# A change to a kernel

A Trainium2 kernel in raw Bass. Each change is traced through the code before it is run; then its result is given, and at the end why.

## The inputs

From the reference program:

~~~python
kernel_name = 'mk_recurrent_d1_jaxref_r4_da2846'
_drawn_inputs = setup_inputs
def setup_inputs(seed: int=0):
    np.random.seed(seed)
    _w = jnp.asarray
    def _L0_attn_setup():
        import jax, jax.numpy as jnp
        import numpy as np
        D_IN = 512
        D_OUT = 512
        NUM_HEADS = 16
        HEAD_DIM = D_OUT // NUM_HEADS
        BLOCK_SIZE = 512
        BATCH = 4
        key = jax.random.key(seed)
        k_x, k_q, k_k, k_v, k_o = jax.random.split(key, 5)
        scale = 1.0 / np.sqrt(D_IN)
        return {'x': jax.random.normal(k_x, (BATCH, BLOCK_SIZE, D_IN), dtype=jnp.float32), 'Wq': jax.random.normal(k_q, (D_OUT, D_IN), dtype=jnp.float32) * scale, 'Wk': jax.random.normal(k_k, (D_OUT, D_IN), dtype=jnp.float32) * scale, 'Wv': jax.random.normal(k_v, (D_OUT, D_IN), dtype=jnp.float32) * scale, 'Wo': jax.random.normal(k_o, (D_OUT, D_OUT), dtype=jnp.float32) * scale}
    _L0_attn_in = _L0_attn_setup()
    def _L0_ffn_setup():
        import jax, jax.numpy as jnp
        import numpy as np
        B, S, D, H = (4, 512, 512, 2048)
        def fwht(x):
            orig_shape = x.shape
            n = orig_shape[-1]
            x = x.reshape(-1, n)
            h = 1
            while h < n:
                xb = x.reshape(-1, n // (2 * h), 2, h)
                a = xb[:, :, 0, :]
                b = xb[:, :, 1, :]
                x = jnp.stack([a + b, a - b], axis=2).reshape(-1, n)
                h *= 2
            scale = jnp.asarray(1.0 / np.sqrt(n), dtype=x.dtype)
            return (x * scale).reshape(orig_shape)
        key = jax.random.key(seed)
        kx, k1, k2, k3 = jax.random.split(key, 4)
        x = jax.random.normal(kx, (B, S, D), dtype=jnp.float32)
        W1 = jax.random.normal(k1, (H, D), dtype=jnp.float32) * (1.0 / np.sqrt(D))
        W2 = jax.random.normal(k2, (D, H), dtype=jnp.float32) * (1.0 / np.sqrt(H))
        W3 = jax.random.normal(k3, (H, D), dtype=jnp.float32) * (1.0 / np.sqrt(D))
        return {'x': x, 'W1': W1, 'W2': W2, 'W3': W3}
    _L0_ffn_in = _L0_ffn_setup()
    _d = {'L0_attn_x': _L0_attn_in['x'], 'L0_attn_Wq': _L0_attn_in['Wq'], 'L0_attn_Wk': _L0_attn_in['Wk'], 'L0_attn_Wv': _L0_attn_in['Wv'], 'L0_attn_Wo': _L0_attn_in['Wo'], 'L0_ffn_W1': _L0_ffn_in['W1'], 'L0_ffn_W2': _L0_ffn_in['W2'], 'L0_ffn_W3': _L0_ffn_in['W3']}
    _x0 = _d['L0_attn_x']
    _d['L0_attn_x'] = jax.random.normal(jax.random.fold_in(jax.random.key(seed), 1), (2, 1024, 512), dtype=_x0.dtype)
    del _x0
    return _d
def setup_inputs(seed=0):
    import zlib
    import numpy as np
    out = dict(_drawn_inputs(seed))
    spreads = {}
    factors = {}
    for name, (base, spread) in spreads.items():
        noise = np.random.default_rng([zlib.crc32(name.encode()), seed]).standard_normal(out[name].shape)
        drawn = base * np.exp(spread * noise) if base else spread * noise
        out[name] = jnp.asarray(drawn.astype(out[name].dtype))
    for name, factor in factors.items():
        out[name] = (out[name] * factor).astype(out[name].dtype)
    return out
~~~

## The kernel

This version passes the check below. Parts that the changes do not touch are left out, as marked.

~~~python
import concourse.bass as bass
from concourse import mybir
from contextlib import ExitStack
import itertools
F32 = mybir.dt.float32
F32R = mybir.dt.float32r
F16 = mybir.dt.float16
BF16 = mybir.dt.bfloat16
ALU = mybir.AluOpType
ACT = mybir.ActivationFunctionType
AX = mybir.AxisListType
P = 128
B, S, D = 2, 1024, 512
HID = 2048
NH, DH = 16, 32
KT = D // P
JT = HID // P
NT = S // P
W = 512
NC = S // W
TPC = W // P
SCALE = float(DH) ** -0.5
# ... lines 23 to 33 left out
NS = len(STEPS)
# ... lines 35 to 42 left out
MT_AT = 7
# ... lines 44 to 48 left out
SQUARES_AT, W13_AT = 5, 2
# ... lines 50 to 59 left out
FFN_SHARE = [4, 5, 4, 3, 5, 3, 4, 4, 4, 3, 5, 4]
X_PARTS = [(0, 1), (1, 2), (2, 3), (3, 4), (4, 6), (6, 8)]
# ... lines 62 to 68 stand in the diff
NORM_AT = [(1, 0), (2, 0)]
FFN_ALL = NH * GROUPS * GMM
# ... lines 71 to 76 left out
def ffn_slot(i):
    return next(g for g in range(-1, SLOTS + DRAIN) if ffn_upto(g) > i)
def build(nc, x, wq, wk, wv, wo, w1w3, w2, hadamard, out):
    qk_parts = nc.dram_tensor("qk_parts", [4, D, S], F32R, kind="Internal").ap()
    w2b_dram = nc.dram_tensor("w2_butterflied", [JT, P, D], F32, kind="Internal").ap()
    g_dram = nc.dram_tensor("w2_transformed", [2, P, JT, D], F32R, kind="Internal").ap()
    ctx = ExitStack()
    with ctx:
        def sb(name, shape, dt, stack=ctx):
            return stack.enter_context(nc.sbuf_tensor(name, shape, dt))
        def bank(name, banks=1):
            return ctx.enter_context(nc.psum_tensor(name, [P, banks, W], F32))
        def sem(name):
            return ctx.enter_context(nc.semaphore(name))
        ident = sb("ident", [P, P], F32)
        had_r = sb("had_r", [P, P], F32R)
        v_scale = sb("v_scale", [P, D], F32)
        v_unscale = sb("v_unscale", [P, KT], F32)
        causal = sb("causal", [P, S], BF16)
        with ExitStack() as r:
            wv_raw = sb("wv_raw", [P, KT, D], F32, r)
# ... lines 98 to 104 stand in the diff
        w13_ssq = sb("w13_ssq", [P, JT], F32)
        w13_pow, w13_scale, w13_half, w13_unscale = (
            sb(n, [P, JT], F32) for n in ("w13_pow", "w13_scale", "w13_half", "w13_unscale"))
        with ExitStack() as r:
            hidden = sb("hidden", [P, JT, S], F32, r)
        w_hi = [sb(f"w{m}_hi", [P, KT, D], F32R) for m in range(3)]
        w_lo = [sb(f"w{m}_lo", [P, KT, D], F32R) for m in range(3)]
        wht_in = [sb(f"wht_in{i}", [P, JT, P], F32) for i in range(2)]
        with ExitStack() as r:
            xb = sb("xb", [P, NT, D], F32, r)
        with ExitStack() as r:
            qk_st = [sb(f"qk_st{i}", [P, 2, S], F32R, r) for i in (1, 2)]
        wo_hi = sb("wo_hi", [P, KT, D], F32R)
        wo_lo = sb("wo_lo", [P, KT, D], F32R)
        with ExitStack() as r:
            widths = [min(W, (c + 1) * W - k * P) for c, k in STEPS]
# ... lines 121 to 126 left out
            w13_hi0 = sb("w13_hi0", [P, 2, D], F16, r)
            w13_lo0 = sb("w13_lo0", [P, 2, D], F16, r)
# ... lines 129 to 132 left out
            qk_lo3 = sb("qk_lo3", [P, W], F32R, r)
            sb("room_before_x", [P, 2 * D - 2 * NT - 3 * P - W], F32, r)
# ... lines 135 to 141 left out
            w13_hi = [w13_hi0, sb("w13_hi1", [P, 2, D], F16, r)]
            w13_lo = [w13_lo0, sb("w13_lo1", [P, 2, D], F16, r)]
            expd = [*stage, sb("expd3", [P, W], F32, r)]
            scan = sb("scan", [P, 2, D], F32, r)
# ... lines 146 to 162 left out
        M = bank("m", 2)
        X = bank("xs")
        O = bank("o")
        const_ready = sem("const_ready")
        had_in = sem("had_in")
        phase_done = sem("phase_done")
        x_loaded = [sem(f"x_loaded{i}") for i in range(len(X_PARTS))]
        weight_in = [sem(f"weight_in{i}") for i in range(5)]
        w2_in = [sem(f"w2_in{i}") for i in range(5)]
        split_hi, split_lo = sem("split_hi"), sem("split_lo")
        stats_done, mv_done, var_done, sqrt_done, newton = (
            sem(n) for n in ("stats_done", "mv_done", "var_done", "sqrt_done", "newton"))
        xn_done, xt_ps, xt_hi_done, xt_lo_done = (
            sem(n) for n in ("xn_done", "xt_ps", "xt_hi_done", "xt_lo_done"))
        proj_ps, proj_hi_done, proj_lo_done = (sem(n) for n in ("proj_ps", "proj_hi_done", "proj_lo_done"))
        wv_in, wv_abs, bound_ps, v_scale_step, unscale_ps, unscale_done = (
            sem(n) for n in ("wv_in", "wv_abs", "bound_ps", "v_scale_step", "unscale_ps", "unscale_done"))
        wv_scaled, wv_hi_done, wv_lo_done = sem("wv_scaled"), sem("wv_hi_done"), sem("wv_lo_done")
        wo_in, wo_hi_done, wo_lo_done = sem("wo_in"), sem("wo_hi_done"), sem("wo_lo_done")
        qk_stored = [sem(f"qk_stored{i}") for i in range(NB)]
        wht_loaded = [sem(f"wht_loaded{i}") for i in range(2)]
        wht_step, wht_stored = sem("wht_step"), sem("wht_stored")
        ones_ready, ssq_ready = sem("ones_ready"), sem("ssq_ready")
        stack_in = [sem(f"stack_in{i}") for i in range(3)]
        max_ps, max_done, mt_ps, m_hi_done, m_lo_done, m_in = (
            sem(n) for n in ("max_ps", "max_done", "mt_ps", "m_hi_done", "m_lo_done", "m_in"))
        scores_ps, exp_done, mask_done, p_hi_done, p_lo_done, pv_done = (
            sem(n) for n in ("scores_ps", "exp_done", "mask_done", "p_hi_done", "p_lo_done", "pv_done"))
        max_begun, mask_begun = sem("max_begun"), sem("mask_begun")
# ... lines 192 to 198 stand in the diff
        ct_ps, ct_hi_done, ct_lo_done, attn_ps, attn_done = (
            sem(n) for n in ("ct_ps", "ct_hi_done", "ct_lo_done", "attn_ps", "attn_done"))
        w2_hi, w2_lo = ([v[:].rearrange("p k c -> p (k c)")[:, i * D:(i + 1) * D] for i in range(2)]
                        for v in (h_hi[1], h_lo[1]))
        had_ready, w2_hi_done, w2_lo_done = sem("had_ready"), sem("w2_hi_done"), sem("w2_lo_done")
        had_ps, g_hi_done, g_lo_done, g_stored = (
            sem(n) for n in ("had_ps", "g_hi_done", "g_lo_done", "g_stored"))
        g_in = [sem(f"g_in{i}") for i in range(2)]
        h_hi_done = [sem(f"h_hi_done{i}") for i in range(2)]
        h_lo_done = [sem(f"h_lo_done{i}") for i in range(2)]
        h_used = [sem(f"h_used{i}") for i in range(2)]
        silu_t, silu_s = sem("silu_t"), sem("silu_s")
        silu_a = [sem(f"silu_a{i}") for i in range(2)]
        x_again = [sem(f"x_again{i}") for i in range(2)]
        y_done = [sem(f"y_done{i}") for i in range(2)]
        y_stored = [sem(f"y_stored{i}") for i in range(2)]
        block = ctx.enter_context(nc.Block())
# ... lines 216 to 222 stand in the diff
            for s in counters:
                e.sem_inc(s, 1)
# ... lines 225 to 231 left out
        QK_GROUPS = ([(c, m, o) for c in range(NC - 1) for m in range(2) for o in range(KT)]
                     + [(NC - 1, m, o) for o in range(KT) for m in range(2)])
        NQK = len(QK_GROUPS)
        NG = NQK + NT
        FIRST_HEAD_GROUP = NQK - 2 * KT + 1
        FIRST_STACK = FIRST_HEAD_GROUP + 2
        def group_bank(g):
            return (F[0], O if g < NQK else SB[0], X if g < NQK else O, F[1])[g % 4][:, 0, :]
# ... lines 240 to 250 stand in the diff
            need, end = max(c * W, k * P), (c + 1) * W
            return min(need, end - 2 * P), need, end
        def max_parts(t):
            half = (t + 1) * P // 2
            if t >= TPC:
                return M[:].rearrange("p b w -> p (b w)")[:, W - half:W + half], [(0, half), (half, 2 * half)]
            return X[:, 0, 0:(t + 1) * P], [(0, (t + 1) * P)]
        def ct_bank(t):
            return (X[:, 0, :], M[:, 1, :])[t] if t < 2 else SB[t % 2][:, 0, :]
        def had_bank(a):
            return (X, O)[a % 2][:, 0, :]
# ... lines 262 to 267 left out
        def load_stack(sp, n):
            for part, of in enumerate((slice(0, 3, 2), slice(0, 4, 3), slice(1, 3))):
# ... lines 270 to 274 left out
        def hidden_part(n, c):
            return hidden[:, n % NH:n % NH + 1, c * W:(c + 1) * W]
# ... lines 277 to 287 left out
        MT_PLAN = {NS * (j - 1) + MT_AT: j for j in range(1, NH)}
# ... lines 289 to 295 left out
        def _(sp):
            begin_at_one(sp, *y_stored)
            def load_weight(b, i):
                if i >= 5:
                    sp.wait_ge(split_lo, split_no(b, i) - 4)
# ... lines 301 to 326 left out
            def project(b):
                for i in range(5 if b == 0 else NQ - 1, NQ):
# ... lines 329 to 331 left out
                sp.dma_start(wv_raw[:], wv.rearrange("(k p) d -> p k d", p=P)).then_inc(wv_in, 16)
                if b == 0:
                    load_slab(1)
                for g, (c, m, o) in enumerate(QK_GROUPS):
                    sp.wait_ge(proj_lo_done, b * NG + g + 1)
                    for part, src in enumerate((qk_hi, qk_lo)):
                        sp.dma_start(qk_parts[2 * m + part, o * P:(o + 1) * P, c * W:(c + 1) * W].bitcast(F32),
                                     src[g % NB][:].bitcast(F32)).then_inc(qk_stored[g % NB], 16)
# ... lines 340 to 350 stand in the diff
                            sp.wait_ge(qk_stored[i], (b * (NQK // NB) + (FIRST_HEAD_GROUP - i) // NB + 1) * QK_STORES)
                        if b > 0:
# ... lines 353 to 355 left out
                        load_stack(sp, b * NH + 1)
                for i in range(NB):
# ... lines 358 to 363 stand in the diff
                if n % NH == 0:
                    sp.wait_ge(split_lo, split_no(n // NH, 5))
                sp.dma_start(w13[:], w1w3[n % NH]).then_inc(w13_in, 16)
# ... lines 367 to 371 left out
            def heads(b):
                n0 = b * NH
                for j in range(NH):
                    n = n0 + j
# ... lines 376 to 384 stand in the diff
                    if b == 0 and j == LAST_SLAB_AT - 1:
                        store_slab(2)
                        load_slab(3)
                    if b == 0 and j == LAST_SLAB_AT + 8:
                        store_slab(D // P - 1)
                sp.wait_ge(w13_lo_done, 4 * (n0 + NH))
                for half in range(2):
                    after(sp, wo_lo_done, b * KT + 2 * half if half else 0)
                    sp.dma_start(w13[:], wo[half * 2 * P:(half + 1) * 2 * P, :].rearrange("(k p) d -> p k d", p=P)
                                 ).then_inc(wo_in, 16)
                sp.wait_ge(p_lo_done, (n0 + NH) * NS)
                if b == 0:
                    sp.wait_ge(wht_stored, D // P * 16)
# ... lines 398 to 402 left out
            def load_w2b(a):
                sp.dma_start(raw[a % 5], w2b_dram[a]).then_inc(w2_in[a % 5], 16)
# ... lines 405 to 455 left out
        def _(pool):
# ... lines 457 to 464 left out
            def slab_step(s, st, half, part):
# ... lines 466 to 475 left out
                if st == 0:
                    pool.wait_ge(wht_loaded[s % 2], (s // 2 + 1) * 16)
                    if s == D // P - 1:
# ... lines 479 to 483 left out
                if n > 1:
                    at = (slice(None), slice(part * n // 2, (part + 1) * n // 2))
                    o, a, c = dv[at][:, :, half, :], sv[at][:, :, 0, :], sv[at][:, :, 1, :]
                else:
                    at = slice(part * h * P // 2, (part + 1) * h * P // 2)
                    o, a, c = dv[:, :, half, at], sv[:, :, 0, at], sv[:, :, 1, at]
                pool.tensor_tensor(o, a, c, ALU.subtract if half else ALU.add).then_inc(wht_step, 1)
            def transform_slab(s, stages=4):
                for st in range(stages):
# ... lines 493 to 499 left out
                pool.affine_select(out=e, in_=e, compare_op=ALU.is_ge, fill=0.0, base=0, pattern=[[1, P]],
                                   channel_multiplier=-1).then_inc(mask_done, 1)
# ... lines 502 to 508 stand in the diff
                pool.tensor_tensor(w13_lo[n % 2][at], w13[at], w13_hi[n % 2][at], ALU.subtract
                                   ).then_inc(w13_lo_done, 1)
# ... lines 511 to 524 left out
            def heads(b):
                for j in range(NH):
# ... lines 527 to 531 left out
                    if j + 1 < NH:
                        for piece in range(4):
                            pool.wait_ge(exp_done, n * NS + 4 + piece)
                            w13_low(n + 1, piece)
# ... lines 536 to 547 left out
            for b in range(B):
# ... lines 549 to 551 left out
                if b == 0:
                    pool.memset(ones_r[:].bitcast(F32), 1.0).then_inc(ones_ready, 1)
                    pool.memset(w13_ssq[:], 0.0).then_inc(ssq_ready, 1)
# ... lines 555 to 564 left out
        def _(act):
            def split_weight(b, i):
                act.wait_ge(weight_in[i % 5], weights_loaded(b, i))
                act.activation(w_hi[i // KT][:, i % KT, :], raw[i % 5], ACT.Copy).then_inc(split_hi, 1)
            def split_wv(b, kt):
                act.wait_ge(wv_scaled, b * KT + kt + 1)
                act.activation(w_hi[2][:, kt, :], wv_raw[:, kt, :], ACT.Copy).then_inc(wv_hi_done, 1)
# ... lines 572 to 575 left out
            def xt(b, t):
# ... lines 577 to 579 left out
                act.activation(xt_hi[:, :, t * P:(t + 1) * P], xt_bank(t).rearrange("p (k c) -> p k c", k=KT),
                               ACT.Copy).then_inc(xt_hi_done, 1)
            def x16(b, t):
                act.wait_ge(xt_lo_done, b * NT + t + 1)
                act.activation(x16_hi[:, :, t * P:(t + 1) * P], xt_bank(t).rearrange("p (k c) -> p k c", k=KT),
                               ACT.Copy, scale=X_TOP).then_inc(x16_hi_done, 1)
            def project(b):
                def qk(g):
                    act.wait_ge(proj_ps, b * NG + g + 1)
                    if b > 0 or g >= NB:
                        act.wait_ge(qk_stored[g % NB], (b * NQK + g) // NB * QK_STORES)
                    act.activation(qk_hi[g % NB][:], group_bank(g), ACT.Copy,
                                   scale=SCALE if QK_GROUPS[g][1] == 0 else 1.0).then_inc(proj_hi_done, 1)
# ... lines 593 to 599 left out
                for g in range(NQK):
# ... lines 601 to 606 left out
                    for t in XT_AFTER.get(g, ()):
                        xt(b, t)
                    if g - 1 in WV_AT:
                        for kt in WV_AT[g - 1]:
# ... lines 611 to 619 stand in the diff
                for t in range(NT):
                    g = NQK + t
# ... lines 622 to 629 stand in the diff
                act.wait_ge(scores_ps, q + 1)
                after(act, p_lo_done, q - NE + 1)
                act.activation(expd[q % NE][:, 0:end - need], SB[q % 2][:, 0, need - start:end - start],
                               ACT.Exp).then_inc(exp_done, 1)
            def probs_hi(q):
# ... lines 635 to 640 left out
                act.activation(p_hi[s][:], expd[q % NE][:, 0:end - need], ACT.Copy
                               ).then_inc(p_hi_done, 1)
            def copy_o(n, c):
                act.wait_ge(pv_done, n * NS + (NS if c else TPC))
                after(act, ctx_done, (n - 1) * NC + c + 1)
                act.activation(o_sb[c][:], O[:, 0, 0:TPC * VN].rearrange("p (t v) -> p t v", v=VN), ACT.Copy
                               ).then_inc(o_copied, 1)
            def tanh(n, c):
                act.wait_ge(ffn_ps, n * GROUPS + 2 * c + 1)
                if n == 3 * KT and c == 0:
                    act.wait_ge(wht_step, D // P * 16)
                if n == 3 * KT + 2 and c == 0:
                    act.wait_ge(wht_stored, D // P * 16)
                after(act, w13_scale_step, scale_steps(n) if n < NH else 0)
                act.activation(hidden_part(n, c), F[0][:], ACT.Tanh, scale=w13_half[:, n % NH:n % NH + 1]).then_inc(tanh_done, 1)
            def w13_squares(n):
# ... lines 657 to 677 stand in the diff
                n0 = b * NH
                act.preload_act_table(ACT.Exp)
                act.wait_ge(split_lo, split_no(b, NQ))
                for i in range(NB):
                    act.wait_ge(qk_stored[i], (b + 1) * (NQK // NB) * QK_STORES)
                for g in range(SLOTS + DRAIN):
# ... lines 684 to 690 left out
                    if 1 <= g <= SLOTS:
                        probs_hi(n0 * NS + g - 1)
# ... lines 693 to 700 stand in the diff
                        maxima_hi(n0 + MT_PLAN[g - 1])
                    if 0 <= g - SLOTS - CT_AT - 1 < 2:
                        ct_high(b, g - SLOTS - CT_AT - 1)
            def ct_high(b, t):
# ... lines 705 to 707 left out
                act.activation(ct_hi[t % 2][:], ct_bank(t).rearrange("p (k c) -> p k c", k=KT),
                               ACT.Copy).then_inc(ct_hi_done, 1)
            def tail(b):
                def hidden_hi(t, halves=(0, 1)):
                    for i in halves:
                        act.wait_ge(h_used[i], 1 + t + b * NT)
                        act.activation(h_hi[i][:], hidden[:, i * (JT // 2):(i + 1) * (JT // 2), bass.ds(t * P, P)],
                                       ACT.Copy).then_inc(h_hi_done[i], 1)
                def w2_high(a):
# ... lines 717 to 719 left out
                    act.activation(w2_hi[a % 2], raw[a % 5], ACT.Copy).then_inc(w2_hi_done, 1)
                def attn_copy(t):
                    act.wait_ge(attn_ps, b * NT + t + 1)
                    act.activation(ctx_nat[:, t, :], M[:, t % 2, :], ACT.Copy).then_inc(attn_done, 1)
# ... lines 724 to 743 left out
                def gate(tp, i):
                    act.wait_ge(h_used[1], 1 + tp * 2 + (i + 1 + b * NT))
                    act.wait_ge(y_stored[i], 1 + (tp + b * NT // 2) * 16)
                    act.activation(y[i][:], F[i][:, 0, :], ACT.Tanh, scale=0.5).then_inc(silu_t, 1)
# ... lines 748 to 770 left out
        def _(dve):
            begin_at_one(dve, *silu_a)
            def split_weight(b, i):
                dve.wait_ge(split_hi, split_no(b, i) + 1)
                hi, lo = w_hi[i // KT], w_lo[i // KT]
                dve.tensor_tensor(lo[:, i % KT, :], raw[i % 5], hi[:, i % KT, :].bitcast(F32),
                                  ALU.subtract).then_inc(split_lo, 1)
# ... lines 778 to 796 left out
            def scale_wv(b, kt):
                dve.wait_ge(v_scale_step, 2)
                dve.wait_ge(wv_in, (b + 1) * 16)
                dve.tensor_tensor(wv_raw[:, kt, :], wv_raw[:, kt, :], v_scale[:], ALU.mult).then_inc(wv_scaled, 1)
            def split_wv(b, kt):
                dve.wait_ge(wv_hi_done, b * KT + kt + 1)
                dve.tensor_tensor(w_lo[2][:, kt, :], wv_raw[:, kt, :], w_hi[2][:, kt, :].bitcast(F32),
                                  ALU.subtract).then_inc(wv_lo_done, 1)
# ... lines 805 to 810 left out
            def normalise(b, half):
                tiles, c = range(half * TPC, (half + 1) * TPC), slice(half * TPC, (half + 1) * TPC)
                n = 2 * b + half
                for t in tiles:
# ... lines 815 to 827 left out
                for t in tiles:
                    dve.tensor_scalar(xb[:, t, :], xb[:, t, :], mv[:, t, 0:1], rstd[:, t:t + 1],
                                      ALU.subtract, ALU.mult).then_inc(xn_done, 1)
            def xt(b, t):
                dve.wait_ge(xt_hi_done, b * NT + t + 1)
                at = (slice(None), slice(None), slice(t * P, (t + 1) * P))
                dve.tensor_tensor(xt_lo[at], xt_bank(t).rearrange("p (k c) -> p k c", k=KT),
                                  xt_hi[at].bitcast(F32), ALU.subtract).then_inc(xt_lo_done, 1)
            def x16(b, t):
                dve.wait_ge(x16_hi_done, x16_no(b, t))
                at = (slice(None), slice(None), slice(t * P, (t + 1) * P))
                dve.scalar_tensor_tensor(x16_lo[at], xt_bank(t).rearrange("p (k c) -> p k c", k=KT), X_TOP,
# ... lines 840 to 858 stand in the diff
                def qk(g):
                    dve.wait_ge(proj_hi_done, b * NG + g + 1)
                    ps, hi = group_bank(g), qk_hi[g % NB][:].bitcast(F32)
                    dve.scalar_tensor_tensor(qk_lo[g % NB][:], ps, SCALE if QK_GROUPS[g][1] == 0 else 1.0, hi,
                                             ALU.mult, ALU.subtract).then_inc(proj_lo_done, 1)
# ... lines 864 to 871 left out
                for g in range(NQK):
# ... lines 873 to 877 left out
                        normalise(b, 1)
                    for t in XT_AFTER.get(g, ()):
# ... lines 880 to 887 stand in the diff
                                wv_absolute(kt)
                        if g == BOUND_AFTER:
                            scale_of_v(0)
                            scale_of_v(1)
                        if g == NQK - 1:
# ... lines 893 to 899 left out
                for t in range(NT):
                    heads_of = lambda v: v.rearrange("p (h d) -> p h d", h=NH)
                    for r in MAX_BEFORE.get(t, []):
                        maxima(b * NH, r)
                    g = NQK + t
# ... lines 905 to 915 stand in the diff
                t = MAX_ORDER[r]
                width = (t + 1) * P
# ... lines 918 to 920 left out
                dve.tensor_tensor_reduce(out=bank, in0=bank,
                                         in1=causal[:, S - width:S], scale=1.0, scalar=LOWEST, op0=ALU.add,
                                         op1=ALU.max, accum_out=mx[n % 2][:, t:t + 1]).then_inc(max_done, 1)
            def maxima_lo(n):
                dve.wait_ge(m_hi_done, n + 1)
                dve.scalar_tensor_tensor(m_lo[:], X[0:NT, 0, 0:P], -1.0, m_hi[:].bitcast(F32), ALU.mult,
# ... lines 927 to 933 left out
            def split_wo(b, kt):
# ... lines 935 to 937 left out
                dve.tensor_scalar(wo_hi[:, kt, :], w13[:, kt % 2, :], v_unscale[:, kt:kt + 1], None, ALU.mult
                                  ).then_inc(wo_hi_done, 1)
                dve.wait_ge(wo_hi_done, b * KT + kt + 1)
                dve.scalar_tensor_tensor(wo_lo[:, kt, :], w13[:, kt % 2, :], v_unscale[:, kt:kt + 1],
# ... lines 942 to 950 left out
            def hide(n, c):
                dve.wait_ge(gate_done, n * NC + c + 1)
                dve.wait_ge(ffn_ps, n * GROUPS + 2 * c + 2)
                after(dve, w13_scale_step, scale_steps(n) if n < NH else 0)
                dve.scalar_tensor_tensor(hidden_part(n, c), hidden_part(n, c), w13_unscale[:, n % NH:n % NH + 1],
                                         F[1][:], ALU.mult, ALU.mult).then_inc(hidden_done, 1)
            def heads(b):
                n0 = b * NH
                for g in range(SLOTS + DRAIN):
                    j, s = divmod(g, NS)
                    for jm, r in MAX_PLAN.get(g - 1, []):
# ... lines 962 to 968 left out
                    for jf, c, m in GROUP_PLAN.get(g - 1, []):
# ... lines 970 to 972 left out
                            hide(n0 + jf, c)
                    if g - 1 in WO_PLAN:
# ... lines 975 to 982 stand in the diff
                dve.wait_ge(ct_hi_done, b * NT + t + 1)
                dve.tensor_tensor(ct_lo[t % 2][:], ct_bank(t).rearrange("p (k c) -> p k c", k=KT),
                                  ct_hi[t % 2][:].bitcast(F32), ALU.subtract).then_inc(ct_lo_done, 1)
            def tail(b):
# ... lines 987 to 992 left out
                def w2_low(a):
# ... lines 994 to 996 left out
                    dve.tensor_tensor(w2_lo[a % 2], raw[a % 5], w2_hi[a % 2].bitcast(F32), ALU.subtract
# ... lines 998 to 1052 left out
        def _(pe):
# ... lines 1054 to 1069 left out
            def project(b):
                def first_groups():
                    def products(g, p):
                        r = QK_GROUPS[g][2]
                        w, v = (w_hi, w_hi, w_lo)[p][0], (xt_hi, xt_lo, xt_hi)[p]
                        for kt in range(KT):
                            if g == 0 and p == 0:
                                pe.wait_ge(split_hi, split_no(b, kt) + 1)
                            if g == 0 and p == 2:
                                pe.wait_ge(split_lo, split_no(b, kt) + 1)
# ... lines 1080 to 1092 left out
                def group(g):
                    if g >= 4:
                        pe.wait_ge(proj_lo_done, b * NG + g - 3)
                    elif b > 0 and g == 3:
                        pe.wait_ge(silu_a[1], 1 + b * (NT // 2))
                    o = group_bank(g)
                    if g < NQK:
                        c, m, r = QK_GROUPS[g]
                        pe.wait_ge(xt_lo_done, b * NT + (c + 1) * TPC)
                        pe.wait_ge(split_lo, split_no(b, (m + 1) * KT))
                    else:
                        t, m = g - NQK, 2
                        pe.wait_ge(wv_lo_done, (b + 1) * KT)
                    for kt in range(KT):
                        if g < NQK:
                            a = [w[m][:, kt, r * P:(r + 1) * P] for w in (w_hi, w_lo)]
                            v = [xt[:, kt, c * W:(c + 1) * W] for xt in (xt_hi, xt_lo)]
# ... lines 1110 to 1120 left out
                for g in range(2, NG):
                    if g - NQK in MAX_BEFORE:
                        pe.wait_ge(proj_lo_done, b * NG + NQK)
                        pe.wait_ge(unscale_done, 1)
                        for r in MAX_BEFORE[g - NQK]:
# ... lines 1126 to 1131 stand in the diff
                    if b == 0 and g == BOUND_AFTER:
# ... lines 1133 to 1139 stand in the diff
                pe.wait_ge(proj_lo_done, (b + 1) * NG - 3)
                ffn(b * NH, 0, FFN_PRE)
            def bound_of_v():
# ... lines 1143 to 1145 left out
                for kt in range(KT):
                    pe.wait_ge(wv_abs, kt + 1)
                    pe.matmul(M[:, 0, :], ones_r[:], w_lo[2][:, kt, :], start=kt == 0, stop=kt == KT - 1
                              ).then_inc(bound_ps, 1)
            def transpose_v_scale():
                pe.wait_ge(v_scale_step, 2)
                pe.wait_ge(x16_lo_done, x16_no(0, 7))
                for kt in range(KT):
# ... lines 1154 to 1160 stand in the diff
                t, q, k = MAX_ORDER[r], q_st[n % NH % 3], k_st[n % NH % 3]
                if r == 0:
                    pe.wait_ge(stack_in[n % NH % 3], stacks_loaded(n))
                if r == 1:
# ... lines 1165 to 1172 stand in the diff
                                   start=True, stop=True)
                mm.then_inc(max_ps, 1)
            def transpose_maxima(n):
                pe.wait_ge(max_done, (n + 1) * NT)
                pe.transpose(X[0:NT, 0, 0:P], mx[n % 2][:], ident[:]).then_inc(mt_ps, 1)
# ... lines 1178 to 1186 left out
            def context(q):
# ... lines 1188 to 1190 left out
                if s == 0 and n % NH == 0:
                    pe.wait_ge(proj_lo_done, (n // NH + 1) * NG)
# ... lines 1193 to 1204 left out
            def ffn(n, first, end):
                for i in range(first, end):
# ... lines 1207 to 1211 left out
                    if g == 1 and k == 0 and n % NH == 0:
                        pe.wait_ge(proj_lo_done, (n // NH + 1) * NG)
                    if k == 0:
                        after(pe, hidden_done if m else gate_done, n * NC + c)
                    w = (w13_hi, w13_hi, w13_lo)[p][n % 2][:, m, kt * P:(kt + 1) * P]
                    v = (x16_hi, x16_lo, x16_hi)[p][:, kt, c * W:(c + 1) * W]
# ... lines 1218 to 1220 left out
            def heads(b):
                n0 = b * NH
                pe.wait_ge(ones_ready, 4 * (b + 1) + 1)
                pe.wait_ge(proj_lo_done, (b + 1) * NG - 2)
# ... lines 1225 to 1230 left out
                for g in range(SLOTS + DRAIN):
# ... lines 1232 to 1237 left out
                    for jm, r in MAX_PLAN.get(g, []):
# ... lines 1239 to 1241 left out
                    for first, end in CTX_PLAN.get(g, []):
                        for q in range(first, end):
# ... lines 1244 to 1251 stand in the diff
                        pe.wait_ge(max_done, (n0 + NH) * NT)
                        pe.wait_ge(m_lo_done, n0 + NH)
# ... lines 1254 to 1323 left out
def kernel(L0_attn_x, L0_attn_Wq, L0_attn_Wk, L0_attn_Wv, L0_attn_Wo, L0_ffn_W1, L0_ffn_W2, L0_ffn_W3):
# ... lines 1325 to 1327 left out
    def tiles(w):
# ... lines 1329 to 1339 left out
        "w1w3": np.ascontiguousarray(np.stack([tiles(L0_ffn_W1), tiles(L0_ffn_W3)], axis=2)),
# ... lines 1341 to 1350 left out
~~~

## The check

Each version is built for the chip and then run in the instruction-level simulator with its race detector on. The run must end, and the outputs must be finite and agree with the reference within bounds. A version can fail by a data race, a semaphore race, a deadlock, NaN or inf, wrong values, a read of memory that it has not written, or a refusal by the build. The simulator fills memory that was never written with NaN and refuses most reads of bytes that still belong to an earlier tile. The race detector takes semaphore waits and drains, with what follows from them, as order. Queue order serves between TensorE's matmuls and transposes, except in the row-tile case below; on another engine it does not order a compute instruction's write after an earlier compute instruction's read, whatever the distance. It also counts as data races, when nothing orders them, two engines on one PSUM bank and 32-partition quadrant, reads included; two matmuls from different row tiles of one tiling mode into one bank and quadrant; and two Pool instructions in which different Q7 cores both read or both write the same 16 partitions, the cores being counted from each operand's start partition. A wait on an engine's compute instruction covers its earlier compute instructions. Most reads of SBUF or PSUM bytes last written under another tensor's name are refused, padding included.

## Change 1, to the kernel above

~~~diff
--- before.py
+++ after.py
@@ -62,7 +62,10 @@
 XT_AFTER = {4: (4,), 5: (5,), 6: (6, 7)}
 X16_AFTER = {2: (0,), 3: (1,), 4: (2, 3), 7: (6, 7), 8: (4,), 9: (5,)}
 X16_ORDER = [t for g in sorted(X16_AFTER) for t in X16_AFTER[g]]
-SQUARES_AFTER, SUM_AFTER = (2 * KT, 3 * KT), 3 * KT + 1
+SCAN_AFTER = {10: (1,), 13: (2, 3)}
+SQUARES_AFTER = {8: (0,), 13: (1,)}
+SQUARES_OF_V = {4: (2,), 5: (3,)}
+SCAN_FIRST, SCAN_GROUP = 4, 3
 SPLIT_WK_AFTER, ROOT_AFTER = 1, 2
 BUSY_FIRST, BUSY_LAST = 42, 6
 STATS_AT = [(0, 1), (1, 1)]
@@ -98,7 +101,8 @@
             wht_mid = sb("wht_mid", [P, JT, P], F32, r)
         ctx_nat = sb("ctx_nat", [P, NT, D], F32)
         w13 = sb("w13", [P, 2, D], F32)
-        stage = [sb(f"stage{i}", [P, D], F32) for i in range(3)]
+        stages = sb("stages", [P, 3, D], F32)
+        stage = [stages[:, i, :] for i in range(3)]
         stats = sb("stats", [P, NT, 6], F32)
         mv = sb("mv", [P, NT, 2], F32)
         var, std, rstd, tmp = (sb(n, [P, NT], F32) for n in ("var", "std", "rstd", "tmp"))
@@ -192,7 +196,7 @@
         o_copied, rden_done, sum_done, ctx_done = (
             sem(n) for n in ("o_copied", "rden_done", "sum_done", "ctx_done"))
         x16_hi_done, x16_lo_done = sem("x16_hi_done"), sem("x16_lo_done")
-        w13_scaled, w13_sum, w13_sum_ps, w13_scale_step, scan_in = sem("w13_scaled"), sem("w13_sum"), sem("w13_sum_ps"), sem("w13_scale_step"), sem("scan_in")
+        w13_scaled, w13_sum, w13_sum_ps, w13_scale_step, scan_in = sem("w13_scaled"), sem("w13_sum"), sem("w13_sum_ps"), sem("w13_scale_step"), [sem(f"scan_in{i}") for i in range(3)]
         w13_in, w13_hi_done, w13_lo_done = sem("w13_in"), sem("w13_hi_done"), sem("w13_lo_done")
         ffn_ps, tanh_done, gate_done, hidden_done = (
             sem(n) for n in ("ffn_ps", "tanh_done", "gate_done", "hidden_done"))
@@ -216,7 +220,7 @@
         NQ = 2 * KT
         def split_no(b, i):
             return b * NQ + i
-        raw = [*(t[:] for t in stage), w13[:, 0, :], w13[:, 1, :]]
+        raw = [*stage, w13[:, 0, :], w13[:, 1, :]]
         def weights_loaded(b, i):
             return (b * len(range(i % 5, NQ, 5)) + i // 5 + 1) * 16
         def begin_at_one(e, *counters):
@@ -240,11 +244,17 @@
         def xt_bank(t):
             return (SB[0][:, 0, :], SB[1][:, 0, :], M[:, 0, :], M[:, 1, :])[t % 4]
         def w13_sum_bank(n):
-            return M[:, 0, W - 2:W] if n == 0 else X[:, 0, W - 1:W]
+            return X[:, 0, W - len(scan_groups[n]):W]
+        scan_groups = [range(1), range(1, SCAN_FIRST)] + [range(t, t + SCAN_GROUP) for t in range(SCAN_FIRST, NH, SCAN_GROUP)]
+        SUM_PLAN = {scan_groups[n][-1] - SCAN_FIRST: n for n in range(1, len(scan_groups))}
+        def scan_tile(t):
+            if t < SCAN_FIRST:
+                return (w13[:], stages[:, 0:2, :], wv_raw[:, 0:2, :], wv_raw[:, 2:4, :])[t]
+            return scan[:]
         def tiles_of(n):
-            return slice(0, 2) if n == 0 else slice(n, n + 1)
-        def scale_steps(n):
-            return 5 * max(n, 1)
+            return slice(scan_groups[n][0], scan_groups[n][-1] + 1)
+        def scale_steps(t):
+            return 5 * next(n + 1 for n, tiles in enumerate(scan_groups) if t in tiles)
         def x16_no(b, t):
             return b * NT + X16_ORDER.index(t) + 1
         def score_cols(c, k):
@@ -340,11 +350,10 @@
                     if b == 0 and g in SLABS:
                         step, slab = SLABS[g]
                         step(slab)
+                    if b == 0:
+                        for t in SCAN_AFTER.get(g, ()):
+                            scan_w13(t)
                     if g == KT:
-                        if b == 0:
-                            sp.wait_ge(split_lo, 5)
-                            sp.dma_start(w13[:], w1w3[1]).then_inc(scan_in, 16)
-                            sp.wait_ge(w13_sum, 1)
                         load_w13(b * NH)
                     if g == FIRST_STACK:
                         for i in range(NB):
@@ -358,6 +367,14 @@
                     sp.wait_ge(qk_stored[i], (b + 1) * (NQK // NB) * QK_STORES)
                 load_w13(b * NH + 1)
                 store_maxima(b * NH)
+            def scan_w13(t):
+                if t > SCAN_FIRST:
+                    sp.wait_ge(w13_sum, t)
+                elif t == 1:
+                    sp.wait_ge(split_lo, NQ)
+                elif t == 2:
+                    sp.wait_ge(wv_lo_done, KT)
+                sp.dma_start(scan_tile(t), w1w3[t]).then_inc(scan_in[t % 3], 16)
             def load_w13(n):
                 after(sp, w13_lo_done, 4 * n)
                 after(sp, wo_lo_done, n // NH * KT)
@@ -376,9 +393,8 @@
                     if j + 2 < NH:
                         after(sp, scores_ps, n * NS)
                         load_stack(sp, n + 2)
-                        if b == 0:
-                            sp.wait_ge(w13_sum, n + 2)
-                            sp.dma_start(scan[:], w1w3[n + 2]).then_inc(scan_in, 16)
+                        if b == 0 and j + SCAN_FIRST < NH:
+                            scan_w13(j + SCAN_FIRST)
                         load_w13(n + 2)
                     if j + 1 < NH:
                         store_maxima(n + 1)
@@ -502,7 +518,7 @@
             def w13_low(n, piece):
                 pool.wait_ge(w13_hi_done, n + 1)
                 at = (slice(None), piece // 2, slice(piece % 2 * (D // 2), (piece % 2 + 1) * (D // 2)))
-                if piece % 2 == 0:
+                if piece % 2 == 0 and n % NH > 0:
                     pool.tensor_scalar(w13[:, piece // 2, :], w13[:, piece // 2, :], w13_scale[:, n % NH:n % NH + 1],
                                        None, ALU.mult).then_inc(w13_scaled, 1)
                 pool.wait_ge(w13_scaled, 2 * n + piece // 2 + 1)
@@ -611,9 +627,9 @@
                             split_wv(b, kt)
                     for t in X16_AFTER.get(g, ()):
                         x16(b, t)
-                    if b == 0 and g in SQUARES_AFTER:
-                        w13_squares(1 - SQUARES_AFTER.index(g))
-                w13_high(b * NH)
+                    if b == 0:
+                        for t in SQUARES_AFTER.get(g, ()):
+                            w13_squares(t)
                 if b == 0:
                     act.wait_ge(had_in, 16)
                     act.activation(had_r[:], had[:], ACT.Copy).then_inc(had_ready, 1)
@@ -622,8 +638,19 @@
                     act.wait_ge(proj_ps, b * NG + g + 1)
                     act.activation(vparts[:, t, :, 0:DH], group_bank(g).rearrange("p (h d) -> p h d", h=NH),
                                    ACT.Copy).then_inc(proj_hi_done, 1)
+                    if t == 1:
+                        scale_first(b * NH)
+                        w13_high(b * NH)
+                    if b == 0:
+                        for tile in SQUARES_OF_V.get(t, ()):
+                            w13_squares(tile)
                     if t == MT_BEFORE - 1:
                         maxima_hi(b * NH)
+            def scale_first(n):
+                act.wait_ge(w13_in, (n + 1) * 16)
+                act.wait_ge(w13_scale_step, scale_steps(0))
+                for m in range(2):
+                    act.activation(w13[:, m, :], w13[:, m, :], ACT.Copy, scale=w13_scale[:, 0:1]).then_inc(w13_scaled, 1)
             def exp(q):
                 c, k = STEPS[q % NS]
                 start, need, end = score_cols(c, k)
@@ -657,21 +684,25 @@
                 if n == 0:
                     act.wait_ge(w13_in, 16)
                 else:
-                    act.wait_ge(scan_in, n * 16)
+                    act.wait_ge(scan_in[n % 3], (n + 2) // 3 * 16)
                 act.wait_ge(ssq_ready, 1)
-                squares, raw_tile = (w13_hi[0], w13) if n < 2 else (scan, scan)
-                act.activation(squares[:], raw_tile[:], ACT.Square, accum_out=w13_ssq[:, n:n + 1]).then_inc(w13_sum, 1)
+                act.activation(scan_tile(n) if n else w13_hi[0][:], scan_tile(n), ACT.Square,
+                               accum_out=w13_ssq[:, n:n + 1]).then_inc(w13_sum, 1)
             def w13_high(n):
                 if n < NH:
                     act.wait_ge(w13_scale_step, scale_steps(n))
                 act.wait_ge(w13_in, (n + 1) * 16)
                 after(act, ffn_ps, (n - 1) * GROUPS)
-                act.activation(w13_hi[n % 2][:], w13[:], ACT.Copy, scale=w13_scale[:, n % NH:n % NH + 1]
-                               ).then_inc(w13_hi_done, 1)
+                if n % NH == 0:
+                    act.wait_ge(w13_scaled, 2 * n + 2)
+                    act.activation(w13_hi[n % 2][:], w13[:], ACT.Copy).then_inc(w13_hi_done, 1)
+                else:
+                    act.activation(w13_hi[n % 2][:], w13[:], ACT.Copy, scale=w13_scale[:, n % NH:n % NH + 1]
+                                   ).then_inc(w13_hi_done, 1)
             def maxima_hi(n):
                 act.wait_ge(mt_ps, n + 1)
-                if 1 <= n < NH - 1:
-                    act.wait_ge(w13_sum_ps, n + 1)
+                if n - 1 in SUM_PLAN:
+                    act.wait_ge(w13_sum_ps, SUM_PLAN[n - 1] + 1)
                 after(act, m_in, n * 32)
                 act.activation(m_hi[:], X[0:NT, 0, 0:P], ACT.Copy, scale=-1.0).then_inc(m_hi_done, 1)
             def heads(b):
@@ -693,8 +724,8 @@
                     for jf, c, m in GROUP_PLAN.get(g - 1, []):
                         if m == 0:
                             tanh(n0 + jf, c)
-                    if b == 0 and s == SQUARES_AT and j + 2 < NH:
-                        w13_squares(j + 2)
+                    if b == 0 and s == SQUARES_AT and j + SCAN_FIRST < NH:
+                        w13_squares(j + SCAN_FIRST)
                     if s == W13_AT and j + 1 < NH:
                         w13_high(n0 + j + 1)
                     if g - 1 in MT_PLAN:
@@ -840,19 +871,18 @@
                                          x16_hi[at], ALU.mult, ALU.subtract).then_inc(x16_lo_done, 1)
             def scale_of_w13(n):
                 at = (slice(None), tiles_of(n))
-                first = scale_steps(n) - 5
                 power, scale = (v[at].bitcast(mybir.dt.int32) for v in (w13_pow, w13_scale))
-                dve.wait_ge(w13_sum_ps, max(n, 1))
+                dve.wait_ge(w13_sum_ps, n + 1)
                 dve.tensor_scalar(power, w13_sum_bank(n).bitcast(mybir.dt.int32), 1, 0x7F800000,
                                   ALU.logical_shift_right, ALU.bitwise_and).then_inc(w13_scale_step, 1)
-                dve.wait_ge(w13_scale_step, first + 1)
+                dve.wait_ge(w13_scale_step, 5 * n + 1)
                 dve.tensor_scalar(scale, power, 0x7F800000, 0, ALU.bitwise_xor, ALU.bitwise_or
                                   ).then_inc(w13_scale_step, 1)
                 dve.tensor_scalar(w13_half[at], w13_pow[at], 2.0 ** 49 / X_TOP, None, ALU.mult
                                   ).then_inc(w13_scale_step, 1)
                 dve.scalar_tensor_tensor(w13_unscale[at], w13_pow[at], 2.0 ** 100 / X_TOP ** 2, w13_pow[at], ALU.mult,
                                          ALU.mult).then_inc(w13_scale_step, 1)
-                dve.wait_ge(w13_scale_step, first + 2)
+                dve.wait_ge(w13_scale_step, 5 * n + 2)
                 dve.tensor_scalar(w13_scale[at], w13_scale[at], 2.0 ** -51, 2.0 ** 76, ALU.mult, ALU.min
                                   ).then_inc(w13_scale_step, 1)
             def project(b):
@@ -880,8 +910,6 @@
                         xt(b, t)
                     for t in X16_AFTER.get(g, ()):
                         x16(b, t)
-                    if b == 0 and g == SUM_AFTER:
-                        scale_of_w13(0)
                     if b == 0:
                         if g in WV_ABS_AFTER:
                             for kt in WV_ABS_AFTER[g]:
@@ -905,11 +933,15 @@
                     dve.wait_ge(proj_hi_done, b * NG + g + 1)
                     dve.tensor_tensor(vparts[:, t, :, DH:2 * DH], heads_of(group_bank(g)), vparts[:, t, :, 0:DH],
                                       ALU.subtract).then_inc(proj_lo_done, 1)
+                    if b == 0 and t == 0:
+                        scale_of_w13(0)
                     if t in ONES_AFTER:
                         dve.memset(k_st[ONES_AFTER.index(t)][STACK:STACK + 2, :].bitcast(F32), 1.0
                                    ).then_inc(ones_ready, 1)
                     if t == MT_BEFORE - 1:
                         maxima_lo(b * NH)
+                        if b == 0:
+                            scale_of_w13(1)
                 for r in range(FIRST_MAX_AT.count(None)):
                     maxima(b * NH + 1, r)
             def maxima(n, r):
@@ -975,8 +1007,8 @@
                         split_wo(b, WO_PLAN[g - 1])
                     if g - 1 in MT_PLAN:
                         maxima_lo(n0 + MT_PLAN[g - 1])
-                        if b == 0 and MT_PLAN[g - 1] + 1 < NH:
-                            scale_of_w13(MT_PLAN[g - 1] + 1)
+                        if b == 0 and MT_PLAN[g - 1] - 1 in SUM_PLAN:
+                            scale_of_w13(SUM_PLAN[MT_PLAN[g - 1] - 1])
                     if 0 <= g - SLOTS - CT_AT - 1 < 2:
                         ct_low(b, g - SLOTS - CT_AT - 1)
             def ct_low(b, t):
@@ -1126,6 +1158,8 @@
                             maxima(b * NH, r)
                     if g - NQK == MT_BEFORE:
                         transpose_maxima(b * NH)
+                        if b == 0:
+                            sum_of_squares(1)
                     group(g)
                     for t in XT_AFTER.get(g, ()):
                         transpose_xn(b, t)
@@ -1133,7 +1167,8 @@
                         bound_of_v()
                     if b == 0 and g == 3 * KT:
                         transpose_v_scale()
-                    if b == 0 and g == SUM_AFTER:
+                    if b == 0 and g == NQK:
+                        pe.wait_ge(proj_lo_done, NQK - 1)
                         sum_of_squares(0)
                 for r in range(FIRST_MAX_AT.count(None)):
                     maxima(b * NH + 1, r)
@@ -1154,7 +1189,7 @@
                     mm = pe.transpose(M[:, 1, kt * P:(kt + 1) * P], v_scale[:, kt * P:(kt + 1) * P], ident[:])
                 mm.then_inc(unscale_ps, 1)
             def sum_of_squares(n):
-                pe.wait_ge(w13_sum, max(n, 1) + 1)
+                pe.wait_ge(w13_sum, scan_groups[n][-1] + 1)
                 pe.matmul(w13_sum_bank(n), ones_r[:].bitcast(F32), w13_ssq[:, tiles_of(n)], start=True, stop=True
                           ).then_inc(w13_sum_ps, 1)
             def maxima(n, r):
@@ -1165,8 +1200,10 @@
                     after(pe, m_lo_done, n)
                 else:
                     after(pe, max_done, n * NT + r - 1)
-                if r == 1 and 2 <= n < NH:
-                    pe.wait_ge(w13_scale_step, scale_steps(n) - 4)
+                if r == 1 and n == 0:
+                    pe.wait_ge(w13_scale_step, 1)
+                if r == 1 and n - 2 in SUM_PLAN:
+                    pe.wait_ge(w13_scale_step, 5 * SUM_PLAN[n - 2] + 1)
                 bank, parts = max_parts(t) if t else (X[:, 0, 0:2 * P], [(0, 2 * P)])
                 for at, end in parts:
                     mm = pe.matmul(bank[:, at:end], q[0:STACK, t * P:(t + 1) * P], k[0:STACK, at:end],
@@ -1244,8 +1281,8 @@
                             context(n0 * NS + q)
                     if g in MT_PLAN:
                         transpose_maxima(n0 + MT_PLAN[g])
-                        if b == 0 and MT_PLAN[g] + 1 < NH:
-                            sum_of_squares(MT_PLAN[g] + 1)
+                        if b == 0 and MT_PLAN[g] - 1 in SUM_PLAN:
+                            sum_of_squares(SUM_PLAN[MT_PLAN[g] - 1])
                     some_ffn(ffn_upto(g) - kept, ffn_upto(g))
                     if g == SLOTS + CT_AT:
                         pe.wait_ge(ctx_done, (n0 + NH - 1) * NC + 1)
~~~

### Trace

1. Hunks in order.
   - Constants: `SCAN_AFTER`, `SQUARES_AFTER`, `SQUARES_OF_V`, `SCAN_FIRST=4`, `SCAN_GROUP=3` replace the old pair.
   - `stage` becomes three slices of one `stages` tensor, and `raw` follows.
   - `scan_in` becomes three semaphores.
   - `w13_sum_bank` is now always in X; `scan_groups`, `SUM_PLAN` and `scan_tile` are new, and `scale_steps` is redefined.
   - SP issues scans of tiles 1, 2, 3 in `project` and of j+4 in `heads`.
   - Pool skips scaling for n%NH==0; ACT does it in `scale_first` at V tile 1, then `w13_high`.
   - Squares move; `maxima_hi` gets a different wait.
   - DVE `scale_of_w13` runs per group; PE sums move to g=16, `MT_BEFORE` and some MT points; the `maxima` waits change.

2. Groups by hand: [0], [1,2,3], [4,5,6], [7,8,9], [10,11,12], [13,14,15]. All 16 tiles are covered. `SUM_PLAN` = {-1:1, 2:2, 5:3, 8:4, 11:5}. `scale_steps(0)`=5, `(1)`=10, `(4)`=15, `(15)`=30. `scale_of_w13(n)` makes five increments and waits 5n+1 and 5n+2, which match. Bank widths 1 and 3 equal `tiles_of(n)`. `stages` has the bytes of the three old tensors.

3. Scan semaphores. Tile t increments `scan_in[t % 3]`, and ACT waits `(n + 2) // 3 * 16`: 1→16 on sem 1, 2→16 on sem 2, 3→16 on sem 0, 4→32 on sem 1, 7→48. Can tile 4's increments meet the wait for tile 1? `scan_w13(4)` has no wait of its own. SP has by then passed `load_w13(1)`, which waits `w13_lo_done` ≥ 4. That needs `w13_hi_done` 1, given by ACT at V tile 1, after squares(1) at g=13. Ordered. Tile 5 waits `w13_sum` ≥ 5, after squares 0 to 4, tile 2 among them. Tile 6 waits for 6 and so follows tile 3. No two in-flight DMAs share a semaphore.

4. Scan destinations.
   - Tile 1 goes to `stages[:, 0:2, :]` after `split_lo` ≥ 8. raw[0] and raw[1] serve weights 0, 5 and 1, 6, all split by then, and each DVE split follows the ACT one.
   - Tiles 2 and 3 go to the halves of `wv_raw` after `wv_lo_done` ≥ 4. The last readers are DVE's `split_wv`, each behind `wv_hi_done`.
   - Tile 4 goes to `scan`. The removed `w13_sum` ≥ 2 wait is replaced by `w13_lo_done` ≥ 4, which covers a later ACT point.
   - Tile t>4 waits `w13_sum` ≥ t, hence square(t-1) is finished with `scan`.

5. Who overwrites afterwards? `expd` reuses `stages`, and `ctx_nat` lies on the freed space of `wv_raw`. ACT's `exp` writes where its own square(1) read and wrote; ACT's queue alone does not order that. PE's `sum_of_squares(1)` waits `w13_sum` ≥ 4 and stands before V group `MT_BEFORE`. Head scores are issued after it, and `exp` waits `scores_ps`. That closes `stages`. The context writes into `ctx_nat` depend on later PE work, so they also follow square(3).

6. X bank at g=16. g=14 used X; `pe.wait_ge(proj_lo_done, NQK - 1)` is 15, so DVE has read group 14, and ACT before it. V groups use F, SB[0] and O, not X. DVE reads the sum in `scale_of_w13(0)` after V tile 0. Does a maximum overwrite X under that read? `r == 1 and n == 0` waits `w13_scale_step` ≥ 1. Whether r=0 uses M rests on `MAX_ORDER`, which is left out. The before-version guarded X only at r==1 for later heads, and it passes, so r=0 there cannot race with a pending scale read of X.

7. Could the r=1 wait at n=0 deadlock? It would if r=1 stood before group 16. `MAX_BEFORE` is left out. From key 1 on, PE has issued sum(0), and DVE runs `scale_of_w13(0)` before its maxima of t=1, so there is no cycle. The explicit wait for 15 after group 16 would be redundant if key 0 existed, because a maximum there would already wait for 16.

8. Sum 1. PE issues `transpose_maxima(0)`, then the sum, which waits `w13_sum` ≥ 4. ACT's square(3) comes at V tile 5, after `proj_ps` of group 21. PE therefore needs `MT_BEFORE` ≥ 6, whose value is left out. With 6, ACT at t=5 runs square(3), then `maxima_hi(0)`, and PE sits before group 22: no cycle. `maxima_hi(0)` has n-1=-1 in `SUM_PLAN` and waits `w13_sum_ps` ≥ 2, so ACT's read of X does not meet PE's write. DVE's `maxima_lo` waits `m_hi_done`, so ACT and DVE reads of X do not coincide. Head 1's r=1 waits `w13_scale_step` ≥ 6, the step that read X.

9. Middle trip. MT_PLAN j=3 lies at g=2·NS+7, with sum 2 waiting `w13_sum` ≥ 7. Square(6) is issued at j=2, s=5, i.e. 2·NS+5, earlier on ACT. Scale(2) gives 15 near 2·NS+8, and `w13_high(4)` needs 15 at 3·NS+2. Last trip: square(15) at 11·NS+5, sum 5 at j=12 (11·NS+7), `w13_high(13)` at 12·NS+2. `maxima_hi(3)` waits 3 and `maxima(4)` r=1 waits 11, both matching.

10. `scale_first`. ACT writes `w13` in place after its own square(0) read it; queue order does not cover a write after a read. `w13_scale_step` ≥ 5 comes from DVE, behind `w13_sum_ps`, behind `w13_sum` ≥ 1. Ordered. The wait is satisfiable: PE and DVE finish tile 0's part without needing ACT beyond tile 0. For b=1 it waits `w13_in` ≥ 272, a load issued after `w13_lo_done` 64 and `wo_lo_done` 4.

11. `w13_scaled` now has two incrementing engines. n=0: ACT gives 1, 2, and `w13_high(0)` waits 2. Pool passes its waits 1, 2 after `w13_hi_done` 1, then gives 3, 4 for n=1, up to 32. ACT's next pair, 33 and 34, follows a load that waited for Pool's `w13_lo_done` 64. ACT waits 2·16+2=34. No increments of the two engines can mix.

12. Values. `w13_scale` comes from exponent bits times powers of two with a power-of-two minimum, so scaling first and then taking the fp16 part gives the same hi and lo as before. The new square outputs are in place in fp32 SBUF, legal for ScalarE.

13. SP stall at g=13 on `wv_lo_done` ≥ 4. If NB is at least 2, ACT's groups 14 and 15 need only stores of groups up to 13; `qk_lo3` indicates four buffers. The stores of groups 10 and 11 are already issued. PE's V groups need the same count, so it is reached without SP.

14. Weighing. The riskiest new access is ACT's in-place write of `w13`, closed by `act.wait_ge(w13_scale_step, scale_steps(0))`. Next comes sum 1 in X, closed by the `w13_sum_ps` wait in `maxima_hi`. The residual risk is a deadlock through the unprinted `MT_BEFORE` or `MAX_BEFORE`. The printed lines show no fault, so a pass is expected.

Verdict before the run: it passes the check (chance of passing: 83 in 100).

### Result

The version passed the check. It also gave the right result on a Trainium2 chip.

## Why change 1 passed

A near version failed with a semaphore race:

~~~text
SemaphoreRace: SP (I-137) increments semaphore 182:scan_in from 16 to 32 and is not ordered after Activation (I-2596)'s wait for it >= 16, which can be met by SP (I-114) (incremented it to 16) and also by this update: on hardware the wait may pass after either.
~~~

From that version to this one:

~~~diff
--- before.py
+++ after.py
@@ -197,5 +197,5 @@
             sem(n) for n in ("o_copied", "rden_done", "sum_done", "ctx_done"))
         x16_hi_done, x16_lo_done = sem("x16_hi_done"), sem("x16_lo_done")
-        w13_scaled, w13_sum, w13_sum_ps, w13_scale_step, scan_in = sem("w13_scaled"), sem("w13_sum"), sem("w13_sum_ps"), sem("w13_scale_step"), sem("scan_in")
+        w13_scaled, w13_sum, w13_sum_ps, w13_scale_step, scan_in = sem("w13_scaled"), sem("w13_sum"), sem("w13_sum_ps"), sem("w13_scale_step"), [sem(f"scan_in{i}") for i in range(3)]
         w13_in, w13_hi_done, w13_lo_done = sem("w13_in"), sem("w13_hi_done"), sem("w13_lo_done")
         ffn_ps, tanh_done, gate_done, hidden_done = (
@@ -375,5 +375,5 @@
                 elif t == 2:
                     sp.wait_ge(wv_lo_done, KT)
-                sp.dma_start(scan_tile(t), w1w3[t]).then_inc(scan_in, 16)
+                sp.dma_start(scan_tile(t), w1w3[t]).then_inc(scan_in[t % 3], 16)
             def load_w13(n):
                 after(sp, w13_lo_done, 4 * n)
@@ -685,5 +685,5 @@
                     act.wait_ge(w13_in, 16)
                 else:
-                    act.wait_ge(scan_in, n * 16)
+                    act.wait_ge(scan_in[n % 3], (n + 2) // 3 * 16)
                 act.wait_ge(ssq_ready, 1)
                 act.activation(scan_tile(n) if n else w13_hi[0][:], scan_tile(n), ACT.Square,
@@ -941,4 +941,6 @@
                     if t == MT_BEFORE - 1:
                         maxima_lo(b * NH)
+                        if b == 0:
+                            scale_of_w13(1)
                 for r in range(FIRST_MAX_AT.count(None)):
                     maxima(b * NH + 1, r)
@@ -1157,4 +1159,6 @@
                     if g - NQK == MT_BEFORE:
                         transpose_maxima(b * NH)
+                        if b == 0:
+                            sum_of_squares(1)
                     group(g)
                     for t in XT_AFTER.get(g, ()):
~~~

The place that could most easily break is ACT's wait for scan tile 1. At g=13 SP issues tiles 2 and 3 (`SCAN_AFTER = {10: (1,), 13: (2, 3)}`), gated by `wv_lo_done`. Nothing there orders them after ACT's square of tile 1, nor after the increment of tile 1's own DMA.

The near version put every scan on one `scan_in`, and ACT waited `n * 16`. The message shows an SP increment from 16 to 32 that could also meet ACT's wait for 16. With `n * 16`, the wait for 16 is the one for tile 1, and the increment from 16 to 32 is tile 2's DMA. The rule comes from the message. The Trainium skill's DMA page adds the reason on the chip: two DMAs in flight on one semaphore can fill the count before the first has landed.

The passing version uses `.then_inc(scan_in[t % 3], 16)` and waits `(n + 2) // 3 * 16`, so tiles 1, 2 and 3 use semaphores 1, 2 and 0. The two versions also differ in `sum_of_squares(1)` and `scale_of_w13(1)`, which the near version lacks. Those lines touch no scan semaphore and come after tile 2's DMA, so they do not remove the reported race; they supply the second `w13_sum_ps` increment that `maxima_hi(0)` waits for. Reuse is ordered too:
- Tile 4 shares semaphore 1 with tile 1. It follows `load_w13(1)`, whose `after(sp, w13_lo_done, 4 * n)` reaches back through `w13_hi_done` to ACT after square(1).
- From tile 5 on, `sp.wait_ge(w13_sum, t)` puts the DMA after square(t-1), hence after tile t-3's wait.

The trace in hindsight. Step 3 decided it: it asked whether a later increment could meet the wait for tile 1, gave tiles 1 to 3 their own semaphores and ordered tiles 4, 5 and 6.

Steps 6, 7, 8 and 13 leaned on left-out values: `MAX_ORDER`, `MAX_BEFORE`, `MT_BEFORE` and `NB`. Step 6 is the weakest, because it argues from the earlier version for r=0 although that version held the first sum in M rather than X. The pass settles that no race in X and no deadlock arises with the real values in the simulator. The stated chip result shows correct output there. It does not show which line protects r=0.

To carry over. When DMA loads are issued further ahead of their consumer, check for each shared semaphore that the next DMA's increment is ordered after the consumer's wait for the previous one, or after the increments that this wait counts. If it is ordered after neither, give the loads in flight separate semaphores and recount the targets.
